# A change to a kernel

A Trainium2 kernel in Tile. Each change is traced through the code before it is run; then its result is given, and at the end why.

## The inputs

From the reference program:

~~~python
kernel_name = 'mk_recurrent_d1_jaxref_r8_0770d9'
_drawn_inputs = setup_inputs
def setup_inputs(seed: int=0):
    np.random.seed(seed)
    _w = jnp.asarray
    def _L0_attn_setup():
        import jax, jax.numpy as jnp
        import numpy as np
        K_FACTOR = 0.5
        key = jax.random.key(seed)
        k1, k2, k3, k4 = jax.random.split(key, 4)
        B, S, H, I = (1, 256, 512, 1376)
        x = jax.random.normal(k1, (B, S, H), dtype=jnp.float32)
        w_gate = jax.random.normal(k2, (I, H), dtype=jnp.float32) * 0.02
        w_up = jax.random.normal(k3, (I, H), dtype=jnp.float32) * 0.02
        w_down = jax.random.normal(k4, (H, I), dtype=jnp.float32) * 0.02
        return {'x': x, 'w_gate': w_gate, 'w_up': w_up, 'w_down': w_down}
    _L0_attn_in = _L0_attn_setup()
    def _L0_ffn_setup():
        import jax, jax.numpy as jnp
        import numpy as np
        DIM = 512
        INTER = 128
        E = 16
        GROUPS = 4
        LIM = 2
        K = 2
        SHARED_INTER = 2 * INTER
        SCALE = 1.0
        key = jax.random.key(seed)
        ks = jax.random.split(key, 16)
        def n(k, shape, s=0.02):
            return jax.random.normal(k, shape, jnp.float32) * s
        return {'x': jax.random.normal(ks[0], (1, 256, DIM), jnp.float32), 'router_w': n(ks[1], (DIM, E)), 'router_b': n(ks[2], (E,)), 'router_bias': n(ks[3], (E,), 1.0), 'ew1': n(ks[4], (E, DIM, INTER)), 'eb1': n(ks[5], (E, INTER)), 'ew2': n(ks[6], (E, DIM, INTER)), 'eb2': n(ks[7], (E, INTER)), 'ew3': n(ks[8], (E, INTER, DIM)), 'eb3': n(ks[9], (E, DIM)), 'sw1': n(ks[10], (DIM, SHARED_INTER)), 'sb1': n(ks[11], (SHARED_INTER,)), 'sw2': n(ks[12], (DIM, SHARED_INTER)), 'sb2': n(ks[13], (SHARED_INTER,)), 'sw3': n(ks[14], (SHARED_INTER, DIM)), 'sb3': n(ks[15], (DIM,))}
    _L0_ffn_in = _L0_ffn_setup()
    _d = {'L0_attn_x': _L0_attn_in['x'], 'L0_attn_w_gate': _L0_attn_in['w_gate'], 'L0_attn_w_up': _L0_attn_in['w_up'], 'L0_attn_w_down': _L0_attn_in['w_down'], 'L0_ffn_router_w': _L0_ffn_in['router_w'], 'L0_ffn_router_b': _L0_ffn_in['router_b'], 'L0_ffn_router_bias': _L0_ffn_in['router_bias'], 'L0_ffn_ew1': _L0_ffn_in['ew1'], 'L0_ffn_eb1': _L0_ffn_in['eb1'], 'L0_ffn_ew2': _L0_ffn_in['ew2'], 'L0_ffn_eb2': _L0_ffn_in['eb2'], 'L0_ffn_ew3': _L0_ffn_in['ew3'], 'L0_ffn_eb3': _L0_ffn_in['eb3'], 'L0_ffn_sw1': _L0_ffn_in['sw1'], 'L0_ffn_sb1': _L0_ffn_in['sb1'], 'L0_ffn_sw2': _L0_ffn_in['sw2'], 'L0_ffn_sb2': _L0_ffn_in['sb2'], 'L0_ffn_sw3': _L0_ffn_in['sw3'], 'L0_ffn_sb3': _L0_ffn_in['sb3']}
    _x0 = _d['L0_attn_x']
    _d['L0_attn_x'] = jax.random.normal(jax.random.fold_in(jax.random.key(seed), 1), (4, 256, 512), dtype=_x0.dtype)
    del _x0
    return _d
def setup_inputs(seed=0):
    import zlib
    import numpy as np
    out = dict(_drawn_inputs(seed))
    spreads = {}
    factors = {}
    for name, (base, spread) in spreads.items():
        noise = np.random.default_rng([zlib.crc32(name.encode()), seed]).standard_normal(out[name].shape)
        drawn = base * np.exp(spread * noise) if base else spread * noise
        out[name] = jnp.asarray(drawn.astype(out[name].dtype))
    for name, factor in factors.items():
        out[name] = (out[name] * factor).astype(out[name].dtype)
    return out
~~~

## The kernel

This version passes the check below. Parts that the changes do not touch are left out, as marked.

~~~python
from contextlib import ExitStack
import concourse.bass as bass
import concourse.tile as tile
from concourse import mybir
from concourse.bass import ts
from concourse.masks import make_identity
from concourse._compat import with_exitstack
F32 = mybir.dt.float32
F16 = mybir.dt.float16
BF16 = mybir.dt.bfloat16
I32 = mybir.dt.int32
AF = mybir.ActivationFunctionType
ALU = mybir.AluOpType
AX = mybir.AxisListType
PSUM = bass.MemoryType.PSUM
DRAM = bass.MemoryType.DRAM
P = 128
H = 512
HC = H // P
I = 1376
IC = (I + P - 1) // P
K_DROP = I // 2
N_TOK = 1024
HALF = 512
TPH = HALF // P
E = 16
NG = 4
EPG = E // NG
NCH = E + 2
# ... lines 30 to 37 stand in the diff
    wg: bass.AP,
    wu: bass.AP,
    wd: bass.AP,
    wexp: bass.AP,
    bcols: bass.AP,
    b3: bass.AP,
    rw: bass.AP,
    rb: bass.AP,
    rbias: bass.AP,
    out: bass.AP,
):
    nc = tc.nc
    const = ctx.enter_context(tc.tile_pool(name="const", bufs=1))
    big = ctx.enter_context(tc.tile_pool(name="big", bufs=1))
    rows = ctx.enter_context(tc.tile_pool(name="rows", bufs=1))
    work = ctx.enter_context(tc.tile_pool(name="work", bufs=2))
    small = ctx.enter_context(tc.tile_pool(name="small", bufs=2))
    route = ctx.enter_context(tc.tile_pool(name="route", bufs=1))
    dram = ctx.enter_context(tc.tile_pool(name="dram", bufs=2, space=DRAM))
    ps = ctx.enter_context(tc.tile_pool(name="ps", bufs=4, space=PSUM))
    ps_y = ctx.enter_context(tc.tile_pool(name="ps_y", bufs=4, space=PSUM))
    def psum(name):
        return ps.tile([P, 512], F32, tag="mm", name=name)
    NT = N_TOK // P
    x_sb = big.tile([P, NT, H], F32, tag="x", name="x_sb")
    for t in range(NT):
        nc.sync.dma_start(x_sb[:, t, :], x[ts(t, P), :])
    wg_sb = big.tile([P, HC, I], F32, tag="wg", name="wg_sb")
    for c in range(HC):
        nc.sync.dma_start(wg_sb[:, c, :], wg[ts(c, P), :])
    rw_sb = const.tile([P, HC, E], F32, tag="rw", name="rw_sb")
    nc.gpsimd.dma_start(rw_sb, rw)
    rb_sb = const.tile([P, E], F32, tag="rb", name="rb_sb")
    nc.gpsimd.dma_start(rb_sb, rb.partition_broadcast(P))
    rbias_sb = const.tile([P, E], F32, tag="rbias", name="rbias_sb")
    nc.gpsimd.dma_start(rbias_sb, rbias.partition_broadcast(P))
    bcols_sb = const.tile([P, 2 * NCH], F32, tag="bcols", name="bcols_sb")
    nc.gpsimd.dma_start(bcols_sb, bcols)
    b3_sb = const.tile([E + 1, H], F32, tag="b3", name="b3_sb")
    nc.gpsimd.dma_start(b3_sb, b3)
    wu_sb = big.tile([P, HC, I], F32, tag="wu", name="wu_sb")
    wd_sb = big.tile([P, IC, H], F32, tag="wd", name="wd_sb")
    def load_down_weights():
        for c in range(HC):
            nc.gpsimd.dma_start(wu_sb[:, c, :], wu[ts(c, P), :])
        full = I // P
        nc.gpsimd.dma_start(
            wd_sb[:, :full, :], wd[: full * P, :].rearrange("(c p) h -> p c h", p=P)
        )
        nc.gpsimd.dma_start(wd_sb[: I - full * P, full, :], wd[full * P :, :])
    ident = const.tile([P, P], F32, tag="ident", name="ident")
    make_identity(nc, ident)
    eps_sb = const.tile([P, 1], F32, tag="eps", name="eps_sb")
    nc.vector.memset(eps_sb, EPS)
    order = const.tile([P, E], F32, tag="order", name="order")
    nc.gpsimd.iota(
        order, [[-1, E]], base=E, channel_multiplier=0, allow_small_or_imprecise_dtypes=True
    )
    ones = const.tile([P, I], BF16, tag="ones", name="ones")
    nc.gpsimd.memset(ones, 1.0)
    xnT = big.tile([P, HC, N_TOK], F32, tag="xnT", name="xnT")
    mv = const.tile([P, NT, 2], F32, tag="mv", name="mv")
    rstd = const.tile([P, NT], F32, tag="rstd", name="rstd")
    def layernorm(half):
        t0 = half * TPH
        for t in range(t0, t0 + TPH):
            st = small.tile([P, 6], F32, tag="st", name=f"st{t}")
            nc.vector.bn_stats(st, x_sb[:, t, :])
# ... lines 106 to 108 left out
        ve = small.tile([P, TPH], F32, tag="ve", name=f"ve{half}")
        nc.vector.tensor_single_scalar(ve, var, EPS, ALU.add)
        sd = small.tile([P, TPH], F32, tag="sd", name=f"sd{half}")
        nc.scalar.activation(sd, var, AF.Sqrt, bias=eps_sb)
# ... lines 113 to 119 left out
        for t in range(t0, t0 + TPH):
            xn = work.tile([P, H], F32, tag="h", name=f"xn{t}", bufs=3)
# ... lines 122 to 124 left out
            pt = psum(f"pt{t}")
# ... lines 126 to 128 left out
    def bc(ap, n):
        return ap.unsqueeze(2).to_broadcast([P, TPH, n])
    def top2(v, n, tag):
        w = order[:, E - n :].unsqueeze(1).to_broadcast([P, TPH, n])
        marks = []
        for step in range(2):
            m = route.tile([P, TPH], F32, tag="tm", name=f"tm{tag}{step}")
            nc.vector.tensor_reduce(m, v, AX.X, ALU.max)
            pr = route.tile([P, TPH, n], F32, tag=f"pr{n}", name=f"pr{tag}{step}")
            nc.vector.tensor_tensor(pr, v, bc(m, n), ALU.is_equal)
            nc.vector.tensor_tensor(pr, pr, w, ALU.mult)
            f = route.tile([P, TPH], F32, tag="tf", name=f"tf{tag}{step}")
            nc.vector.tensor_reduce(f, pr, AX.X, ALU.max)
            oh = route.tile([P, TPH, n], F32, tag=f"oh{n}_{step}", name=f"oh{tag}{step}")
            nc.vector.tensor_tensor(oh, pr, bc(f, n), ALU.is_equal)
            marks.append(oh)
            if step == 0:
                v2 = route.tile([P, TPH, n], F32, tag=f"v2{n}", name=f"v2{tag}")
                nc.vector.scalar_tensor_tensor(v2, oh, NEG, v, ALU.mult, ALU.add)
                v = v2
        both = route.tile([P, TPH, n], F32, tag=f"both{n}", name=f"both{tag}")
        nc.vector.tensor_add(both, marks[0], marks[1])
        return both
    def router(half):
        t0 = half * TPH
# ... lines 154 to 164 left out
        lg = route.tile([P, TPH, E], F32, tag="lg", name=f"lg{half}")
# ... lines 166 to 168 left out
        mx = route.tile([P, TPH], F32, tag="mx", name=f"mx{half}")
        nc.vector.tensor_reduce(mx, lg, AX.X, ALU.max)
        nc.vector.tensor_tensor(lg, lg, bc(mx, E), ALU.subtract)
        sc = route.tile([P, TPH, E], F32, tag="sc", name=f"sc{half}")
        nc.scalar.activation(sc, lg, AF.Exp)
        sm = route.tile([P, TPH], F32, tag="sm", name=f"sm{half}")
# ... lines 175 to 180 left out
        gm = route.tile([P, TPH, NG], F32, tag="gm", name=f"gm{half}")
# ... lines 182 to 184 left out
        keep = top2(gm, NG, f"g{half}")
        nc.vector.tensor_scalar(keep, keep, -1.0, -NEG, ALU.add, ALU.mult)
        mk = route.tile([P, TPH, E], F32, tag="mk", name=f"mk{half}")
# ... lines 188 to 193 left out
        gate = top2(mk, E, f"e{half}")
# ... lines 195 to 207 left out
        for lo, n in COLS:
# ... lines 209 to 223 left out
        def __init__(self, tiles, on_act, name):
            self.tiles, self.on_act, self.name = tiles, on_act, name
            self.cand = small.tile([P, len(tiles)], I32, tag=f"cand{on_act}", name=f"cand{name}")
            nc.vector.memset(self.cand.bitcast(F32), 2.0)
            self.bit = 30
# ... lines 229 to 263 left out
        def finish(self):
            while self.bit >= 0:
                self.step()
            n = len(self.tiles)
            if self.on_act:
                one = small.tile([P, n], I32, tag="one", name=f"one{self.name}")
                nc.vector.memset(one, 1)
                nxt = small.tile([P, n], I32, tag="nxt", name=f"nxt{self.name}")
                nc.vector.tensor_tensor(nxt, self.cand, one, ALU.add)
                cnt = small.tile([P, n], F32, tag="cntx", name=f"cntx{self.name}")
                for i in range(n):
                    self.count(i, cnt[:, i : i + 1], nxt.bitcast(F32)[:, i : i + 1])
                up = small.tile([P, n], I32, tag="up", name=f"up{self.name}")
                nc.vector.tensor_single_scalar(up, cnt, float(K_DROP - 1), ALU.is_le)
                nc.vector.tensor_tensor(self.cand, self.cand, up, ALU.add)
            return self.cand.bitcast(F32)
    def drop_smallest(t, s, a, thr):
        junk = work.tile([P, I], BF16, tag="junk_d", name=f"jl{t}", bufs=1)
        below = small.tile([P, 1], F32, tag="below", name=f"below{t}")
        nc.vector.tensor_scalar(junk, a, thr, None, ALU.is_lt, ALU.add, accum_out=below)
# ... lines 284 to 292 left out
        w = work.tile([P, 3 * H], F32, tag="wexp", name=f"wexp{half}_{e}")
        nc.sync.dma_start(w, wexp[e])
        return w
    def moe(half, gT, gd, each):
        cols = slice(half * HALF, (half + 1) * HALF)
        y = []
        for j in range(TPH):
            py = ps_y.tile([P, H], F32, tag="y", name=f"py{half}_{j}")
            nc.tensor.matmul(py, gT[:, ts(j, P)], b3_sb, start=True, stop=False)
            y.append(py)
        def up(e):
            w = load_expert(half, e)
            gb = None
            if e < E:
                gb = work.tile([P, HALF], F32, tag="gb", name=f"gb{half}_{e}", bufs=3)
                nc.sync.dma_start(gb, gd[e].partition_broadcast(P))
            pa, pb = psum(f"pa{half}_{e}"), psum(f"pb{half}_{e}")
            for k, pk in enumerate((pa, pb)):
                for c in range(HC):
                    nc.tensor.matmul(
                        pk,
                        w[:, k * H + c * P : k * H + (c + 1) * P],
                        xnT[:, c, cols],
                        start=(c == 0),
                        stop=(c == HC - 1),
                    )
            h = work.tile([P, HALF], F32, tag="h", name=f"h{half}_{e}", bufs=3)
            nc.scalar.activation(h, pa, AF.Silu, bias=bcols_sb[:, e : e + 1])
            nc.vector.scalar_tensor_tensor(
                h, pb, bcols_sb[:, NCH + e : NCH + e + 1], h, ALU.add, ALU.mult
            )
            if gb is not None:
                nc.gpsimd.tensor_tensor(h, h, gb, ALU.mult)
            return w, h
# ... lines 327 to 340 left out
        for j in range(TPH):
            gj = work.tile([P, H], F32, tag="g", name=f"g{half}_{j}", bufs=TPH)
            nc.scalar.activation(gj, y[j], AF.Silu)
            g.append(gj)
        return g
    def up_down(t, s, g):
        for lo, n in COLS:
            pu = psum(f"pu{t}_{lo}")
            for c in range(HC):
                nc.tensor.matmul(
                    pu[:, :n],
                    xnT[:, c, ts(t, P)],
                    wu_sb[:, c, lo : lo + n],
                    start=(c == 0),
                    stop=(c == HC - 1),
                )
            nc.vector.tensor_mul(s[:, lo : lo + n], s[:, lo : lo + n], pu[:, :n])
        sT = work.tile([P, IC, P], F32, tag="sT", name=f"sT{t}", bufs=1)
        for c0 in range(0, IC, 4):
            n = min(4, IC - c0)
            pt = psum(f"ps{t}_{c0}")
            for c in range(c0, c0 + n):
                w = min(P, I - c * P)
                nc.tensor.transpose(pt[:w, ts(c - c0, P)], s[:, c * P : c * P + w], ident)
            full = min(n, I // P - c0)
            nc.scalar.copy(
                sT[:, c0 : c0 + full, :],
                pt[:, : full * P].rearrange("p (c n) -> p c n", c=full),
            )
            if full < n:
                w = I - (c0 + full) * P
                nc.scalar.copy(sT[:w, c0 + full, :], pt[:w, ts(full, P)])
        po = psum(f"po{t}")
        for c in range(IC):
            w = min(P, I - c * P)
            nc.tensor.matmul(
                po, sT[:w, c, :], wd_sb[:w, c, :], start=(c == 0), stop=(c == IC - 1)
            )
        nc.vector.tensor_mul(g, po, g)
        nc.gpsimd.tensor_tensor(g, g, x_sb[:, t, :], ALU.add)
        nc.sync.dma_start(out[ts(t, P), :], g)
    for half in range(2):
        layernorm(half)
    load_down_weights()
    routed = [router(half) for half in range(2)]
    S, A = {}, {}
    def half_moe(half):
        t0 = half * TPH
        searches = [
            Search([A[t0], A[t0 + 1]], False, f"d{half}"),
            Search([A[t0 + 2], A[t0 + 3]], True, f"a{half}"),
        ]
        def each(e):
            if e < E:
                for _ in range(2):
                    for q in searches:
                        q.step()
            elif e == E:
                for i, q in enumerate(searches):
                    thr = q.finish()
                    for k in range(2):
                        t = t0 + 2 * i + k
                        drop_smallest(t, S[t], A[t], thr[:, k : k + 1])
        return moe(half, *routed[half], each)
    for t in range(TPH):
        S[t], A[t] = gate_proj(t)
    g0 = half_moe(0)
    for j in range(TPH):
        up_down(j, S[j], g0[j])
        S[TPH + j], A[TPH + j] = gate_proj(TPH + j)
# ... lines 411 to 416 stand in the diff
    def experts(routed, shared):
        sh = shared.reshape(H, 2, P).transpose(1, 0, 2)
        w = np.concatenate([routed, sh], 0)
        return w.reshape(NCH, HC, P, P).transpose(0, 2, 1, 3).reshape(NCH, P, H)
    w3 = np.concatenate([a["L0_ffn_ew3"], a["L0_ffn_sw3"].reshape(2, P, H)], 0)
    wexp = np.concatenate(
        [
            experts(a["L0_ffn_ew1"], a["L0_ffn_sw1"]),
            experts(a["L0_ffn_ew2"], a["L0_ffn_sw2"]),
            w3,
        ],
        2,
    )
    bcols = np.concatenate(
        [
            a["L0_ffn_eb1"],
            a["L0_ffn_sb1"].reshape(2, P),
            a["L0_ffn_eb2"],
            a["L0_ffn_sb2"].reshape(2, P),
        ],
        0,
    ).T
    arrays = {
        "x": a["L0_attn_x"].reshape(N_TOK, H),
        "wg": a["L0_attn_w_gate"].T,
        "wu": a["L0_attn_w_up"].T,
        "wd": a["L0_attn_w_down"].T,
        "wexp": wexp,
        "bcols": bcols,
        "b3": np.concatenate([a["L0_ffn_eb3"], a["L0_ffn_sb3"][None]], 0),
        "rw": a["L0_ffn_router_w"].reshape(HC, P, E).transpose(1, 0, 2),
        "rb": a["L0_ffn_router_b"],
        "rbias": a["L0_ffn_router_bias"],
    }
    return {k: np.ascontiguousarray(v) for k, v in arrays.items()}
def kernel(**inputs):
    import concourse.bacc as _bacc
    import concourse.tile as _tile
    from concourse import mybir as _mybir
    from concourse.bass_utils import run_bass_kernel_spmd as _run
    nc = _bacc.Bacc("TRN2", target_bir_lowering=False, num_devices=1)
    arrays, args = {}, []
    for name, a in _layout(inputs).items():
        arrays[f"in_{name}_dram"] = a
        args.append(
            nc.dram_tensor(f"in_{name}_dram", a.shape, _mybir.dt.from_np(a.dtype), kind="ExternalInput").ap()
        )
    args.append(nc.dram_tensor("out_0_dram", (N_TOK, H), F32, kind="ExternalOutput").ap())
    with _tile.TileContext(nc) as tc:
        swiglu_topk_gated_by_moe_kernel(tc, *args)
    r = _run(nc, [arrays], core_ids=[0])
    return r.results[0]["out_0_dram"].reshape(inputs["L0_attn_x"].shape)
~~~

## The check

Each version is built for the chip and then run in the instruction-level simulator with its race detector on. The run must end, and the outputs must be finite and agree with the reference within bounds. A version can fail by a data race, a semaphore race, a deadlock, NaN or inf, wrong values, a read of memory that it has not written, or a refusal by the build. The simulator fills memory that was never written with NaN and refuses most reads of bytes that still belong to an earlier tile. Tile gives a tile its slot at its first write; tiles of one tag take their slots in the order in which the code first writes them, while other ready work may be reordered; a deadlock over slots is found when the kernel is built. The race detector takes semaphore waits and drains, with what follows from them, as order. Queue order serves between TensorE's matmuls and transposes, except in the row-tile case below; on another engine it does not order a compute instruction's write after an earlier compute instruction's read, whatever the distance. It also counts as data races, when nothing orders them, two engines on one PSUM bank and 32-partition quadrant, reads included; two matmuls from different row tiles of one tiling mode into one bank and quadrant; and two Pool instructions in which different Q7 cores both read or both write the same 16 partitions, the cores being counted from each operand's start partition. A wait on an engine's compute instruction covers its earlier compute instructions. Most reads of SBUF or PSUM bytes last written under another tensor's name are refused, padding included.

## Change 1, to the kernel above

~~~diff
--- before.py
+++ after.py
@@ -30,8 +30,22 @@
 EPS = 1e-5
 NEG = -3.0e38
 COLS = [(0, 512), (512, 512), (1024, I - 1024)]
+AIM = K_DROP + 3.5
+C0 = 0.78
+DENS = 0.6135
+NEAR = 3.6**2
+GAINS = (1.0, 1.0, 0.5, 0.5, 0.5)
+ROW_BUFS = 4
+X_BUFS = 4
+WA = 4 * N_TOK + 14 * P
+SLOTS = 2
+GW = I + E
+A11, A12, A21, A22, S1, S2, S4 = range(7)
+S3 = A21
+AT = {"m1": 0, "m6": 3, "m7": 4, "m5": 6, "c22": 7, "m2": 8, "m3": 9, "m4": 12, "done": 13}
+PERIOD = 7
 @with_exitstack
-def swiglu_topk_gated_by_moe_kernel(
+def general_path(
     ctx: ExitStack,
     tc: tile.TileContext,
     x: bass.AP,
@@ -411,6 +425,747 @@
     g1 = half_moe(1)
     for j in range(TPH):
         up_down(TPH + j, S[TPH + j], g1[j])
+@with_exitstack
+def quick_path(
+    ctx: ExitStack,
+    tc: tile.TileContext,
+    x: bass.AP,
+    wg: bass.AP,
+    wu: bass.AP,
+    wd: bass.AP,
+    wexp: bass.AP,
+    bcols: bass.AP,
+    b3: bass.AP,
+    rw: bass.AP,
+    rb: bass.AP,
+    rbias: bass.AP,
+    out: bass.AP,
+    flag: bass.AP,
+):
+    nc = tc.nc
+    NT = N_TOK // P
+    NP = NT // 2
+    const = ctx.enter_context(tc.tile_pool(name="const", bufs=1))
+    big = ctx.enter_context(tc.tile_pool(name="big", bufs=1))
+    rows = ctx.enter_context(tc.tile_pool(name="rows", bufs=1))
+    work = ctx.enter_context(tc.tile_pool(name="work", bufs=2))
+    small = ctx.enter_context(tc.tile_pool(name="small", bufs=2))
+    route = ctx.enter_context(tc.tile_pool(name="route", bufs=1))
+    ps = ctx.enter_context(tc.tile_pool(name="ps", bufs=8, space=PSUM))
+    def psum(name):
+        return ps.tile([P, 512], F32, tag="mm", name=name)
+    ctx.enter_context(tc.manual_schedule())
+    def load_x(t, again=""):
+        xt = work.tile([P, H], F32, tag="x", name=f"x{again}{t}", bufs=X_BUFS)
+        nc.sync.dma_start(xt, x[ts(t, P), :])
+        return xt
+    wg_sb = big.tile([P, HC * GW], F32, tag="wA", name="wg_sb").rearrange("p (c n) -> p c n", c=HC)
+    wg_v = wg.rearrange("(c p) n -> p c n", p=P)
+    GQ = GW // 4
+    UQ = I // 4
+    def load_wg(q):
+        hi = min((q + 1) * GQ, I)
+        nc.sync.dma_start(wg_sb[:, :, q * GQ : hi], wg_v[:, :, q * GQ : hi])
+    X = {0: load_x(0)}
+    load_wg(0)
+    X[NP] = load_x(NP)
+    load_wg(2)
+    load_wg(1)
+    nc.sync.dma_start(wg_sb[:, :, I:], rw)
+    load_wg(3)
+    for t in (1, NP + 1):
+        X[t] = load_x(t)
+    zeros = work.tile([P, HALF], F32, tag="m", name="zeros")
+    nc.vector.memset(zeros, 0.0)
+    pw = psum("pw")
+    def warm(n):
+        nc.tensor.matmul(pw[:, :n], zeros[:, :P], zeros[:, :n], start=True, stop=True)
+    for n in (512, 512):
+        warm(n)
+    nc.scalar.activation(zeros[:, :1], zeros[:, :1], AF.Silu)
+    ident = const.tile([P, P], F32, tag="ident", name="ident")
+    make_identity(nc, ident)
+    rb_sb = const.tile([P, E], F32, tag="rb", name="rb_sb")
+    nc.gpsimd.dma_start(rb_sb, rb.partition_broadcast(P))
+    rbias_sb = const.tile([P, E], F32, tag="rbias", name="rbias_sb")
+    nc.gpsimd.dma_start(rbias_sb, rbias.partition_broadcast(P))
+    bcols_sb = const.tile([P, 2 * NCH], F32, tag="bcols", name="bcols_sb")
+    nc.gpsimd.dma_start(bcols_sb, bcols)
+    ones = const.tile([P, P], F32, tag="ones", name="ones")
+    nc.gpsimd.memset(ones, 1.0)
+    def iota(n, step, base, mult, name):
+        v = const.tile([P, n], F32, tag=name, name=name)
+        nc.gpsimd.iota(
+            v, [[step, n]], base=base, channel_multiplier=mult, allow_small_or_imprecise_dtypes=True
+        )
+        return v
+    order = iota(E, -1, E, 0, "order")
+    iota8 = iota(8, 1, K_DROP, 0, "iota8")
+    rowid = iota(3, 1, 3 * P * E, 3, "rowid")
+    expid = iota(1, 0, E, 0, "expid")
+    xs = big.tile([P, 7, 2, HALF], F32, tag="xs", name="xs")
+    mv = const.tile([P, NP, 2, 2], F32, tag="mv", name="mv")
+    rstd = const.tile([P, NP, 2], F32, tag="rstd", name="rstd")
+    def stats(j, k):
+        st = small.tile([P, 6], F32, tag="st", name=f"st{j}_{k}")
+        nc.vector.bn_stats(st, X[j + NP * k])
+        nc.vector.bn_aggr(mv[:, j, k, :], st)
+    def scale(j, k, n):
+        r = rstd[:, j, k : k + n]
+        ve = small.tile([P, n], F32, tag="ve", name=f"ve{j}_{k}")
+        nc.vector.tensor_single_scalar(ve, mv[:, j, k : k + n, 1], EPS, ALU.add)
+        ri = r.bitcast(I32)
+        nc.vector.tensor_single_scalar(ri, ve.bitcast(I32), 1, ALU.logical_shift_right)
+        nc.vector.tensor_scalar(ri, ri, -1.0, float(0x5F3759DF), ALU.mult, ALU.add)
+        q = small.tile([P, n], F32, tag="q", name=f"q{j}_{k}")
+        for _ in range(3):
+            nc.vector.tensor_mul(q, r, r)
+            nc.vector.tensor_mul(q, q, ve)
+            nc.vector.tensor_scalar(q, q, -0.5, 1.5, ALU.mult, ALU.add)
+            nc.vector.tensor_mul(r, r, q)
+    def centred(j, k, scaled=True):
+        xn = work.tile([P, H], F32, tag="xn", name=f"xn{j + NP * k}")
+        mean = mv[:, j, k, 0:1]
+        if scaled:
+            nc.vector.tensor_scalar(
+                xn, X[j + NP * k], mean, rstd[:, j, k : k + 1], ALU.subtract, ALU.mult
+            )
+        else:
+            nc.vector.tensor_scalar(xn, X[j + NP * k], mean, None, ALU.subtract)
+        return xn
+    def turn(j, k, xn):
+        pt = psum(f"pt{j + NP * k}")
+        for c in range(HC):
+            nc.tensor.transpose(pt[:, ts(c, P)], xn[:, ts(c, P)], ident)
+        nc.scalar.copy(
+            xs[:, 2 * k : 2 * k + 2, :, ts(j, P)],
+            pt.rearrange("p (b c n) -> p b c n", b=2, c=2),
+        )
+    def sums(j):
+        def blk(b):
+            return xs[:, b, :, ts(j, P)]
+        nc.vector.tensor_add(blk(S1), blk(A21), blk(A22))
+        nc.vector.tensor_sub(blk(S2), blk(S1), blk(A11))
+        nc.vector.tensor_sub(blk(S3), blk(A11), blk(A21))
+        nc.vector.tensor_sub(blk(S4), blk(A12), blk(S2))
+    def weight_sums(eng, b11, b21, b12, b22, t1, t2, t4):
+        eng.tensor_sub(t1, b12, b11)
+        eng.tensor_sub(t2, b22, t1)
+        eng.tensor_sub(t4, b21, t2)
+        eng.tensor_sub(b12, b22, b12)
+    class Unit:
+        wide = HALF
+        def acc(self, which):
+            return psum(f"p{which}{self.name}")[:, : self.n]
+        def copy(self, which):
+            v = work.tile([P, HALF], F32, tag=which, name=f"{which}{self.name}")[:, : self.n]
+            nc.scalar.copy(v, self.al)
+            return v
+        def m1(self):
+            self.al = self.acc("al")
+            self.mm(self.al, A11, "b11", True)
+            self.m = self.copy("m")
+        def m6(self):
+            self.mm(self.al, S2, "t2", False)
+            self.u = self.copy("u")
+        def m7(self):
+            self.be = self.acc("be")
+            self.mm(self.be, S3, "b12", True)
+        def m5(self):
+            self.mm(self.al, S1, "t1", False)
+            self.v = self.copy("v")
+        def c22(self):
+            self.out22()
+        def m2(self):
+            self.de = self.acc("de")
+            self.mm(self.de, A12, "b21", True)
+            self.out11()
+        def m3(self):
+            self.mm(self.al, S4, "b22", False)
+            self.out12()
+        def m4(self):
+            self.mm(self.be, A22, "t4", False)
+            self.out21()
+        def done(self):
+            pass
+    def mul_acc(acc, terms, first):
+        for i, (a, b) in enumerate(terms):
+            nc.tensor.matmul(
+                acc, a, b, start=first and i == 0, stop=i == len(terms) - 1,
+                skip_group_check=not first,
+            )
+    def tsum(tag, n, name):
+        return big.tile([P, GW], F32, tag=tag, name=name)[:, : 2 * n].rearrange(
+            "p (c n) -> p c n", c=2
+        )
+    def blocks(w, n, names):
+        d = {"b11": w[:, 0:2, :n], "b21": w[:, 2:4, :n], "b12": w[:, 0:2, n:], "b22": w[:, 2:4, n:]}
+        for k in ("t1", "t2", "t4"):
+            d[k] = tsum(k, n, f"{k}{names}")
+        return d
+    KEYS = ("b11", "b21", "b12", "b22", "t1", "t2", "t4")
+    def sum_quarter(d, lo, n, eng):
+        weight_sums(eng, *(d[k][:, :, lo : lo + n] for k in KEYS))
+    lg = route.tile([P, NT, E], F32, tag="lg", name="lg")
+    asum = const.tile([P, NT], F32, tag="asum", name="asum")
+    S, A = {}, {}
+    for j in range(NP):
+        for k in range(2):
+            S[j + NP * k] = rows.tile([P, GW], F32, tag=f"s{j}_{k}", name=f"s{j}_{k}")
+    class Columns(Unit):
+        def __init__(self, name, d, j, q, n, half):
+            self.name, self.d, self.j, self.q, self.n = f"{name}{j}_{q}", d, j, q, n
+            self.top, self.bot = S[j], S[j + NP]
+            self.l, self.r = slice(q * n, (q + 1) * n), slice(half + q * n, half + (q + 1) * n)
+        def mm(self, acc, blk, key, first):
+            lo = self.q * self.n
+            mul_acc(
+                acc,
+                [
+                    (xs[:, blk, c, ts(self.j, P)], self.d[key][:, c, lo : lo + self.n])
+                    for c in range(2)
+                ],
+                first,
+            )
+    class Gate(Columns):
+        def out22(self):
+            nc.vector.tensor_tensor(self.bot[:, self.r], self.be, self.v, ALU.add)
+        def out11(self):
+            nc.vector.tensor_tensor(self.top[:, self.l], self.de, self.m, ALU.add)
+        def out12(self):
+            hi = min(self.r.stop, I)
+            n = hi - self.r.start
+            nc.scalar.activation(self.top[:, self.r.start : hi], self.al[:, :n], AF.Silu)
+            if hi == I:
+                nc.vector.tensor_tensor(lg[:, self.j, :], self.al[:, n:], rb_sb, ALU.add)
+        def out21(self):
+            nc.vector.tensor_tensor(self.bot[:, self.l], self.be, self.u, ALU.add)
+            if self.q:
+                nc.vector.tensor_tensor(lg[:, self.j + NP, :], self.bot[:, I:], rb_sb, ALU.add)
+        def done(self):
+            if self.q:
+                half = GW // 2
+                nc.scalar.activation(self.top[:, :half], self.top[:, :half], AF.Silu)
+                nc.scalar.activation(self.bot[:, :I], self.bot[:, :I], AF.Silu)
+    def gate_plain(t, q):
+        n, j, k = GQ, t % NP, t // NP
+        pz = psum(f"pz{t}_{q}")[:, :n]
+        mul_acc(
+            pz,
+            [
+                (xs[:, 2 * k + c // 2, c % 2, ts(j, P)], wg_sb[:, c, q * n : (q + 1) * n])
+                for c in range(HC)
+            ],
+            True,
+        )
+        hi = min((q + 1) * n, I)
+        w = hi - q * n
+        r = rstd[:, 0, 0:1] if t == 0 else 1.0
+        nc.scalar.activation(S[t][:, q * n : hi], pz[:, :w], AF.Silu, scale=r)
+        if hi == I:
+            if t == 0:
+                nc.vector.scalar_tensor_tensor(
+                    lg[:, t, :], pz[:, w:], r, rb_sb, ALU.mult, ALU.add
+                )
+            else:
+                nc.vector.tensor_tensor(lg[:, t, :], pz[:, w:], rb_sb, ALU.add)
+    bad = const.tile([P, NT + 1], F32, tag="bad", name="bad")
+    def absolute(j):
+        for k in range(2):
+            t = j + NP * k
+            A[t] = rows.tile([P, I], F32, tag="row", name=f"a{t}", bufs=ROW_BUFS)
+            nc.scalar.activation(
+                A[t], S[t][:, :I], AF.Abs, accum_out=asum[:, 2 * j + k : 2 * j + k + 1]
+            )
+            yield
+    def search(j):
+        n, t0 = 2, 2 * j
+        a = [A[j], A[j + NP]]
+        def col(name, m=n):
+            return small.tile([P, m], F32, tag=name, name=f"{name}{j}")
+        total = asum[:, t0 : t0 + n]
+        c = col("c")
+        nc.vector.tensor_single_scalar(c, total, C0 / I, ALU.mult)
+        slope = small.tile([P, len(GAINS), n], F32, tag="slope", name=f"slope{j}")
+        for k, gain in enumerate(GAINS):
+            nc.vector.tensor_single_scalar(
+                slope[:, k, :], total, -gain / (DENS * I * I), ALU.mult
+            )
+        yield
+        d, m = col("d"), col("m_")
+        for k in range(len(GAINS)):
+            junk = work.tile([P, I], BF16, tag="junk", name=f"ja{j}_{k}", bufs=1)
+            nc.scalar.activation(
+                junk, a[0], AF.Sign, bias=c[:, 0:1], scale=-1.0, accum_out=d[:, 0:1]
+            )
+            junk = rows.tile([P, I], F32, tag="w", name=f"jd{j}_{k}")
+            nc.vector.tensor_scalar(
+                junk, a[1], c[:, 1:2], None, ALU.is_lt, ALU.add, accum_out=d[:, 1:2]
+            )
+            yield
+            yield
+            nc.vector.tensor_scalar(d[:, 0:1], d[:, 0:1], 0.5, I / 2 - AIM, ALU.mult, ALU.add)
+            nc.vector.tensor_single_scalar(d[:, 1:2], d[:, 1:2], -AIM, ALU.add)
+            nc.vector.tensor_mul(m, d, d)
+            nc.vector.scalar_tensor_tensor(m, m, NEAR, slope[:, k, :], ALU.is_gt, ALU.mult)
+            nc.vector.tensor_mul(d, d, m)
+            nc.vector.tensor_add(c, c, d)
+            yield
+        cnt = col("cnt")
+        v = small.tile([P, n, 8], F32, tag="v", name=f"v8{j}")
+        for i in range(n):
+            junk = work.tile([P, I], BF16, tag="junk", name=f"jc{j}_{i}", bufs=1)
+            nc.scalar.activation(
+                junk, a[i], AF.Sign, bias=c[:, i : i + 1], scale=-1.0,
+                accum_out=cnt[:, i : i + 1],
+            )
+            w = rows.tile([P, I], F32, tag="w", name=f"w{j}_{i}")
+            nc.vector.scalar_tensor_tensor(
+                w, a[i], c[:, i : i + 1], a[i], ALU.is_lt, ALU.mult
+            )
+            yield
+            nc.vector.max(v[:, i, :], w)
+            yield
+        nc.vector.tensor_scalar(cnt, cnt, 0.5, I / 2, ALU.mult, ALU.add)
+        def b8(ap):
+            return ap.unsqueeze(2).to_broadcast([P, n, 8])
+        hit = small.tile([P, n, 8], F32, tag="hit", name=f"hit{j}")
+        nc.vector.tensor_tensor(
+            hit, iota8.unsqueeze(1).to_broadcast([P, n, 8]), b8(cnt), ALU.is_equal
+        )
+        nc.vector.tensor_mul(hit, hit, v)
+        thr = col("thr")
+        nc.vector.tensor_reduce(thr, hit, AX.X, ALU.add)
+        nc.vector.tensor_tensor(hit, v, b8(thr), ALU.is_gt)
+        over = col("over")
+        nc.vector.tensor_reduce(over, hit, AX.X, ALU.add)
+        nc.vector.scalar_tensor_tensor(over, over, float(K_DROP), cnt, ALU.add, ALU.is_equal)
+        nc.vector.scalar_tensor_tensor(over, thr, 0.0, over, ALU.is_gt, ALU.mult)
+        nc.vector.tensor_scalar(bad[:, t0 : t0 + n], over, -1.0, 1.0, ALU.mult, ALU.add)
+        yield
+        for i in range(n):
+            s = S[j + NP * i][:, :I]
+            nc.vector.scalar_tensor_tensor(
+                s, a[i], thr[:, i : i + 1], s, ALU.is_gt, ALU.mult
+            )
+            yield
+    def bc(ap, n):
+        return ap.unsqueeze(2).to_broadcast([P, NT, n])
+    def top2(v, n, tag):
+        w = order[:, E - n :].unsqueeze(1).to_broadcast([P, NT, n])
+        marks = []
+        for step in range(2):
+            m = route.tile([P, NT], F32, tag="tm", name=f"tm{tag}{step}")
+            nc.vector.tensor_reduce(m, v, AX.X, ALU.max)
+            yield
+            pr = route.tile([P, NT, n], F32, tag=f"pr{n}", name=f"pr{tag}{step}")
+            nc.vector.tensor_tensor(pr, v, bc(m, n), ALU.is_equal)
+            nc.vector.tensor_tensor(pr, pr, w, ALU.mult)
+            f = route.tile([P, NT], F32, tag="tf", name=f"tf{tag}{step}")
+            nc.vector.tensor_reduce(f, pr, AX.X, ALU.max)
+            oh = route.tile([P, NT, n], F32, tag=f"oh{n}_{step}", name=f"oh{tag}{step}")
+            nc.vector.tensor_tensor(oh, pr, bc(f, n), ALU.is_equal)
+            marks.append(oh)
+            yield
+            if step == 0:
+                v2 = route.tile([P, NT, n], F32, tag="lg" if n == E else f"v2{n}", name=f"v2{tag}")
+                nc.vector.scalar_tensor_tensor(v2, oh, NEG, v, ALU.mult, ALU.add)
+                v = v2
+        both = route.tile([P, NT, n], F32, tag=f"both{n}", name=f"both{tag}")
+        nc.vector.tensor_add(both, marks[0], marks[1])
+        return both
+    def scores():
+        mx = route.tile([P, NT], F32, tag="mx", name="mx")
+        nc.vector.tensor_reduce(mx, lg, AX.X, ALU.max)
+        nc.vector.tensor_tensor(lg, lg, bc(mx, E), ALU.subtract)
+        sc = route.tile([P, NT, E], F32, tag="sc", name="sc")
+        nc.scalar.activation(sc, lg, AF.Exp)
+        yield
+        yield
+        sm = route.tile([P, NT], F32, tag="sm", name="sm")
+        nc.vector.tensor_reduce(sm, sc, AX.X, ALU.add)
+        nc.vector.reciprocal(sm, sm)
+        nc.vector.tensor_tensor(sc, sc, bc(sm, E), ALU.mult)
+        nc.vector.tensor_tensor(
+            sc, sc, rbias_sb.unsqueeze(1).to_broadcast([P, NT, E]), ALU.add
+        )
+        return sc
+    slots, mix, routed_w = [], [], []
+    def fetch(part, table, index):
+        nc.gpsimd.indirect_dma_start(
+            out=part, out_offset=None, in_=table,
+            in_offset=bass.IndirectOffsetOnAxis(ap=index, axis=0),
+        )
+    w_rows = wexp.rearrange("e p (k h) -> (e p k) h", k=3)
+    def routing():
+        sc = yield from scores()
+        yield
+        gm = route.tile([P, NT, NG], F32, tag="gm", name="gm")
+        nc.vector.tensor_reduce(
+            gm, sc.rearrange("p t (g e) -> p t g e", g=NG), AX.X, ALU.max
+        )
+        keep = yield from top2(gm, NG, "g")
+        nc.vector.tensor_scalar(keep, keep, -1.0, -NEG, ALU.add, ALU.mult)
+        mk = route.tile([P, NT, E], F32, tag="mk", name="mk")
+        nc.vector.tensor_tensor(
+            mk.rearrange("p t (g e) -> p (t g) e", g=NG),
+            sc.rearrange("p t (g e) -> p (t g) e", g=NG),
+            keep.rearrange("p t g -> p (t g)").unsqueeze(2).to_broadcast([P, NT * NG, EPG]),
+            ALU.add,
+        )
+        yield
+        both = yield from top2(mk, E, "e")
+        for _ in range(3):
+            yield
+        pc = psum("pc")
+        nc.tensor.matmul(
+            pc[:, : NT * E], ones, both.rearrange("p t e -> p (t e)"), start=True, stop=True
+        )
+        yield
+        yield
+        use = route.tile([P, E], F32, tag="use", name="use")
+        nc.vector.tensor_reduce(
+            use, pc[:, : NT * E].rearrange("p (t e) -> p e t", t=NT), AX.X, ALU.add
+        )
+        nc.vector.scalar_tensor_tensor(use, use, 0.0, order, ALU.is_gt, ALU.mult)
+        first = route.tile([P, 8], F32, tag="first", name="first")
+        nc.vector.max(first, use)
+        nc.vector.tensor_single_scalar(
+            bad[:, NT : NT + 1], first[:, SLOTS : SLOTS + 1], 0.0, ALU.is_gt
+        )
+        back = route.tile([P, SLOTS], F32, tag="back", name="back")
+        nc.vector.tensor_single_scalar(back, first[:, :SLOTS], -3.0 * P, ALU.mult)
+        wrow = route.tile([P, SLOTS, 3], I32, tag="wrow", name="wrow")
+        for j in range(SLOTS):
+            nc.vector.tensor_scalar(wrow[:, j, :], rowid, back[:, j : j + 1], None, ALU.add)
+        grow = route.tile([P, SLOTS], I32, tag="grow", name="grow")
+        nc.vector.tensor_scalar(
+            grow, first[:, :SLOTS], -1.0, expid[:, 0:1], ALU.mult, ALU.add
+        )
+        for j in range(SLOTS):
+            w = w12(f"r{j}")
+            for k in range(2):
+                fetch(w[:, ts(k, H)], w_rows, wrow[:, j, k : k + 1])
+            routed_w.append(w)
+        for j in range(SLOTS):
+            b3r = work.tile([P, H], F32, tag="xn", name=f"b3r{j}")
+            fetch(b3r, b3, grow[:, j : j + 1])
+            b = route.tile([P, 2], F32, tag=f"bs{j}", name=f"bs{j}")
+            gs = route.tile([P, NT], F32, tag=f"gs{j}", name=f"gs{j}")
+            slots.append((wrow[:, j, 2:3], b))
+            mix.append((gs, b3r))
+        yield
+        gates = both
+        nc.vector.tensor_mul(gates, both, sc)
+        for j in range(SLOTS):
+            mark = route.tile([P, E], F32, tag="mark", name=f"mark{j}")
+            nc.vector.tensor_scalar(mark, use, first[:, j : j + 1], None, ALU.is_equal)
+            for k in range(2):
+                tmp = route.tile([P, E], F32, tag="btmp", name=f"btmp{j}{k}")
+                nc.vector.scalar_tensor_tensor(
+                    tmp, bcols_sb[:, k * NCH : k * NCH + E], 1.0, mark, ALU.mult, ALU.mult,
+                    accum_out=slots[j][1][:, k : k + 1],
+                )
+            pick = route.tile([P, NT, E], F32, tag="mk", name=f"pick{j}")
+            nc.vector.tensor_tensor(
+                pick, gates, mark.unsqueeze(1).to_broadcast([P, NT, E]), ALU.mult
+            )
+            nc.vector.tensor_reduce(mix[j][0], pick, AX.X, ALU.add)
+            yield
+    class Up(Columns):
+        def times(self, s, acc, part):
+            nc.vector.tensor_tensor(part, acc, part, ALU.add)
+            nc.gpsimd.tensor_tensor(s, s, part, ALU.mult)
+        def out22(self):
+            self.times(self.bot[:, self.r], self.be, self.v)
+        def out11(self):
+            self.times(self.top[:, self.l], self.de, self.m)
+        def out12(self):
+            s = self.top[:, self.r]
+            nc.vector.tensor_mul(s, s, self.al)
+        def out21(self):
+            self.times(self.bot[:, self.l], self.be, self.u)
+    class Expert(Unit):
+        n = HALF
+        def __init__(self, name, w, b1, b2, i):
+            self.name, self.b1, self.b2, self.i = name, b1, b2, i
+            at = {"b12": 0, "b22": 1, "b11": 2, "b21": 3, "t1": 4, "t2": 5, "t4": 6}
+            self.d = {
+                k: w[:, 2 * P * i : 2 * P * (i + 1)].rearrange("p (c n) -> p c n", c=2)
+                for k, i in at.items()
+            }
+        def prepare(self):
+            weight_sums(nc.vector, *(self.d[k] for k in KEYS))
+        def mm(self, acc, blk, key, first):
+            mul_acc(acc, [(self.d[key][:, c, :], xs[:, blk, c, :]) for c in range(2)], first)
+        def out22(self):
+            self.ht, self.hb = hid[self.i][:, :HALF], hid[self.i][:, HALF:]
+            nc.vector.tensor_tensor(self.v, self.be, self.v, ALU.add)
+            nc.scalar.activation(self.hb, self.v, AF.Silu, bias=self.b1)
+        def out11(self):
+            nc.vector.scalar_tensor_tensor(self.m, self.de, self.b2, self.m, ALU.add, ALU.add)
+        def out12(self):
+            nc.scalar.activation(self.ht, self.al, AF.Silu, bias=self.b1)
+            nc.vector.tensor_mul(self.ht, self.ht, self.m)
+        def out21(self):
+            nc.vector.scalar_tensor_tensor(self.u, self.be, self.b2, self.u, ALU.add, ALU.add)
+            nc.vector.tensor_mul(self.hb, self.hb, self.u)
+    def experts_out(t, g, ex):
+        def down_expert(name, which):
+            py = psum(f"py{name}{t}")
+            mul_acc(py, [(h[:, ts(t, P)], w) for w, h in which], True)
+            return py
+        acc = b3s[0]
+        for gs, b3r in mix:
+            nc.vector.scalar_tensor_tensor(g, b3r, gs[:, t : t + 1], acc, ALU.mult, ALU.add)
+            acc = g
+        py = down_expert("s", ex[:2])
+        nc.vector.tensor_add(g, g, py)
+        yield
+        for j, (gs, b3r) in enumerate(mix):
+            py = down_expert(f"r{j}", ex[2 + j : 3 + j])
+            nc.vector.scalar_tensor_tensor(g, py, gs[:, t : t + 1], g, ALU.mult, ALU.add)
+            yield
+        nc.scalar.activation(g, g, AF.Silu)
+    def turn_product(t, sT):
+        s = S[t]
+        for c0 in range(0, IC, 4):
+            n = min(4, IC - c0)
+            pt = psum(f"ps{t}_{c0}")
+            for c in range(c0, c0 + n):
+                w = min(P, I - c * P)
+                nc.tensor.transpose(pt[:w, ts(c - c0, P)], s[:, c * P : c * P + w], ident)
+            full = min(n, I // P - c0)
+            nc.scalar.copy(
+                sT[:, c0 : c0 + full, :],
+                pt[:, : full * P].rearrange("p (c n) -> p c n", c=full),
+            )
+            if full < n:
+                w = I - (c0 + full) * P
+                nc.scalar.copy(sT[:w, c0 + full, :], pt[:w, ts(full, P)])
+    def finish(t, g, sT, xt, pieces=1):
+        for k in range(pieces):
+            cols = ts(k, H // pieces)
+            po = psum(f"po{t}_{k}")[:, : H // pieces]
+            terms = []
+            for c in range(IC):
+                w = min(P, I - c * P)
+                terms.append((sT[:w, c, :], wd_sb[:w, c, cols]))
+            mul_acc(po, terms, True)
+            nc.vector.tensor_mul(g[:, cols], po, g[:, cols])
+            add = nc.gpsimd if pieces == 1 else nc.vector
+            add.tensor_tensor(g[:, cols], g[:, cols], xt[:, cols], ALU.add)
+            nc.sync.dma_start(out[ts(t, P), cols], g[:, cols])
+    class Filler:
+        def __init__(self):
+            self.jobs, self.credit = [], 0.0
+        def one(self):
+            while self.jobs:
+                try:
+                    next(self.jobs[0])
+                    return
+                except StopIteration:
+                    self.jobs.pop(0)
+        def draw(self, share):
+            self.credit += share
+            while self.credit >= 1:
+                self.credit -= 1
+                self.one()
+        def rest(self):
+            while self.jobs:
+                self.one()
+    V, G = nc.vector, nc.gpsimd
+    filler = Filler()
+    dg = blocks(wg_sb, GW // 2, "g")
+    stats(0, 0)
+    turn(0, 0, centred(0, 0, scaled=False))
+    warm(256)
+    gate_plain(0, 0)
+    scale(0, 0, 1)
+    stats(0, 1)
+    scale(0, 1, 1)
+    x4n = centred(0, 1)
+    gate_plain(0, 2)
+    turn(0, 1, x4n)
+    x0n = centred(0, 0)
+    X[2] = load_x(2)
+    X[NP + 2] = load_x(NP + 2)
+    def w12(name):
+        return big.tile([P, 7 * 2 * P], F32, tag="w12", name=f"w12_{name}", bufs=2)
+    shared_w = [w12("s0"), w12("s1")]
+    for i in range(2):
+        nc.sync.dma_start(shared_w[i][:, : 2 * H], wexp[E + i, :, : 2 * H])
+    wu_sb = big.tile([P, IC * H], F32, tag="wB", name="wu_sb")[:, : HC * I].rearrange(
+        "p (c n) -> p c n", c=HC
+    )
+    for c in range(HC):
+        nc.sync.dma_start(wu_sb[:, c, :], wu[ts(c, P), :])
+    gate_plain(NP, 0)
+    q0 = [dg[k][:, :, :GQ] for k in KEYS]
+    q1 = [dg[k][:, :, GQ:] for k in KEYS]
+    gate_plain(0, 1)
+    gate_plain(NP, 2)
+    weight_sums(V, *q0)
+    gate_plain(0, 3)
+    turn(0, 0, x0n)
+    stats(1, 0)
+    stats(1, 1)
+    scale(1, 0, 2)
+    xa, xb = centred(1, 0), centred(1, 1)
+    gate_plain(NP, 1)
+    turn(1, 0, xa)
+    turn(1, 1, xb)
+    gate_plain(NP, 3)
+    weight_sums(G, *q1)
+    sums(1)
+    sums(0)
+    for t in (3, NP + 3):
+        X[t] = load_x(t)
+    shared = []
+    for i in range(2):
+        e = E + i
+        b1, b2 = bcols_sb[:, e : e + 1], bcols_sb[:, NCH + e : NCH + e + 1]
+        shared.append(Expert(f"s{i}", shared_w[i], b1, b2, i))
+    routed, hid, w3, b3s, du = [], [], [], [], {}
+    def make_routed(i):
+        b = slots[i][1]
+        routed.append(Expert(f"r{i}", routed_w[i], b[:, 0:1], b[:, 1:2], 2 + i))
+        routed[i].prepare()
+    def gate(j, q):
+        return 0.35, lambda: Gate("g", dg, j, q, GQ, GW // 2)
+    def up(j, q):
+        return 0.9, lambda: Up("u", du, j, q, UQ, I // 2)
+    plan = [gate(j, q) for j in range(1, NP) for q in range(2)]
+    g_end = PERIOD * len(plan)
+    plan += [(1.0, lambda: shared[0]), (1.0, lambda: shared[1])]
+    plan += [up(j, q) for j in range(2) for q in range(2)]
+    r_at = PERIOD * len(plan)
+    plan += [(1.0, lambda: routed[0]), (1.0, lambda: routed[1])]
+    plan += [up(j, q) for j in range(2, NP) for q in range(2)]
+    end = PERIOD * len(plan)
+    hooks = {}
+    def at(slot, fn, *args):
+        hooks.setdefault(slot, []).append((fn, args))
+    def bring(j, slot):
+        got = {}
+        at(slot, stats, j, 0)
+        at(slot + 1, stats, j, 1)
+        at(slot + 2, scale, j, 0, 2)
+        for k in range(2):
+            at(slot + 4 + k, lambda k=k: got.update({k: centred(j, k)}))
+            at(slot + 6 + k, lambda k=k: turn(j, k, got[k]))
+        at(slot + 8, sums, j)
+    bring(2, 2)
+    bring(3, 16)
+    at(g_end - 4, shared[0].prepare)
+    at(g_end + 2, shared[1].prepare)
+    def after_gate():
+        moe = big.tile([P, HC * GW], F32, tag="wA", name="moe")
+        hid.extend(moe[:, ts(i, N_TOK)] for i in range(4))
+        for i in range(2):
+            w3.append(moe[:, 4 * N_TOK + i * H : 4 * N_TOK + (i + 1) * H])
+            nc.sync.dma_start(w3[i], wexp[E + i, :, 2 * H :])
+        du.update(blocks(wu_sb, I // 2, "u"))
+        for q in range(2):
+            sum_quarter(du, q * UQ, UQ, G)
+    at(g_end + 6, after_gate)
+    way = Filler()
+    at(g_end + 6, way.jobs.append, routing())
+    at(r_at - 5, way.rest)
+    at(r_at - 4, make_routed, 0)
+    at(r_at + 2, make_routed, 1)
+    def fetch_w3():
+        w = w12("w3")
+        for i in range(SLOTS):
+            w3.append(w[:, ts(i, H)])
+            fetch(w3[2 + i], w_rows, slots[i][0])
+        b3s.append(w[:, 2 * H : 3 * H])
+        nc.sync.dma_start(b3s[0], b3[E].partition_broadcast(P))
+    at(r_at + 13, fetch_w3)
+    tiles = [j + NP * k for j in range(NP) for k in range(2)]
+    place, y, again = [], {}, {}
+    ahead = 4
+    def begin_y():
+        for k in ("t1", "t2", "t4"):
+            w = big.tile([P, GW], F32, tag=k, name=f"{k}y")
+            place.extend([w[:, :H], w[:, GW // 2 : GW // 2 + H]])
+    def experts(i):
+        t = tiles[i]
+        y[t] = place[i % len(place)]
+        yield from experts_out(t, y[t], list(zip(w3, hid)))
+    at(end - 20, lambda: [again.update({t: load_x(t, "r")}) for t in tiles[:3]])
+    filler.jobs += [absolute(0), search(0), absolute(1), search(1), absolute(2), absolute(3)]
+    lines = {}
+    for slot in range(end + AT["done"] - PERIOD + 1):
+        if slot % PERIOD == 0 and slot < end:
+            share, make = plan[slot // PERIOD]
+            lines[slot] = make()
+        for begun, unit in list(lines.items()):
+            for part, k in AT.items():
+                if begun + k == slot:
+                    getattr(unit, part)()
+        for fn, args in hooks.get(slot, []):
+            fn(*args)
+        if slot == r_at + PERIOD:
+            filler.jobs += [search(2), search(3)]
+        way.one()
+        filler.draw(share)
+    begin_y()
+    wd_sb = big.tile([P, IC * H], F32, tag="wB", name="wd_sb").rearrange("p (c n) -> p c n", c=IC)
+    full = I // P
+    for c0, c1 in ((0, 4), (4, 8), (8, full)):
+        nc.sync.dma_start(
+            wd_sb[:, c0:c1, :], wd[c0 * P : c1 * P, :].rearrange("(c p) h -> p c h", p=P)
+        )
+    nc.sync.dma_start(wd_sb[: I - full * P, full, :], wd[full * P :, :])
+    flat = big.tile([P, 7, 2, HALF], F32, tag="xs", name="sT").rearrange("p b c n -> p (b c n)")
+    sT = [
+        flat[:, i * IC * P : (i + 1) * IC * P].rearrange("p (c n) -> p c n", c=IC)
+        for i in range(5)
+    ]
+    for i in range(ahead):
+        for _ in experts(i):
+            filler.one()
+    turn_product(tiles[0], sT[0])
+    for i, t in enumerate(tiles):
+        if i + 1 < NT:
+            turn_product(tiles[i + 1], sT[(i + 1) % len(sT)])
+        if i + 3 < NT:
+            again[tiles[i + 3]] = load_x(tiles[i + 3], "r")
+        finish(t, y[t], sT[i % len(sT)], again[t], pieces=2 if i == NT - 1 else 1)
+        if i + ahead < NT:
+            for _ in experts(i + ahead):
+                filler.draw(2)
+        if i == NT - 3:
+            filler.rest()
+            worst = small.tile([P, 1], F32, tag="worst", name="worst")
+            nc.vector.tensor_reduce(worst, bad, AX.X, ALU.add)
+            pf = psum("pf")
+            nc.tensor.matmul(pf[:1, :1], worst, ones[:, 0:1], start=True, stop=True)
+            nc.vector.tensor_single_scalar(flag[:1, :], pf[:1, :1], 0.0, ALU.is_gt)
+def swiglu_topk_gated_by_moe_kernel(
+    tc: tile.TileContext,
+    x: bass.AP,
+    wg: bass.AP,
+    wu: bass.AP,
+    wd: bass.AP,
+    wexp: bass.AP,
+    bcols: bass.AP,
+    b3: bass.AP,
+    rw: bass.AP,
+    rb: bass.AP,
+    rbias: bass.AP,
+    out: bass.AP,
+):
+    nc = tc.nc
+    args = (x, wg, wu, wd, wexp, bcols, b3, rw, rb, rbias, out)
+    with ExitStack() as keep:
+        pool = keep.enter_context(tc.tile_pool(name="flag", bufs=1))
+        flag = pool.tile([P, 1], I32, tag="flag", name="flag")
+        quick_path(tc, *args, flag)
+        v = nc.values_load(flag[0:1, 0:1], min_val=0, max_val=1)
+        with tc.If(v > 0):
+            general_path(tc, *args)
 def _layout(inputs):
     import numpy as np
     a = {k: np.asarray(v) for k, v in inputs.items()}
~~~

### Trace

1. The diff in order.
   - Hunk 1 adds constants: `AIM`, `GAINS`, `GW = I + E` = 1392, the block ids `A11..S4`, the slot table `AT`, `PERIOD = 7`. It renames the old kernel `general_path`.
   - Hunk 2 adds `quick_path`:
     - its own pools and an eight-bank PSUM tag `mm`;
     - `manual_schedule`, so instructions stand in written order;
     - single-buffer tags `wA`, `wB`, `xs`, `t1`, `t2`, `t4`, and `w12` with two;
     - small tiles `mv`, `rstd`, `lg`, `asum`, `bad`;
     - Winograd-style block products, a threshold search, a two-expert routing path with indirect DMAs, and the output loop.
   - Its end adds a wrapper that owns `flag`, loads it as a register and runs `general_path` under `tc.If`.

2. Weights. `GQ` = 1392 // 4 = 348. `load_wg(0)` covers 0:348, `load_wg(1)` 348:696, `load_wg(2)` 696:1044, and `load_wg(3)` 1044:1376, since `min(1392, I)` cuts it. Columns 1376:1392 come from `nc.sync.dma_start(wg_sb[:, :, I:], rw)`, with `rw` laid out as [128, 4, 16]. Every column that the last quarter reads therefore has a writer.

3. Is the block algebra right? `t1 = b12-b11`, `t2 = b22-t1`, `t4 = b21-t2`, and last `b12 = b22-b12`. `sums` gives S1 = A21+A22, S2 = S1-A11, S3 = A11-A21 in A21's place, S4 = A12-S2.
   - `al` holds M1, copied to `m`; plus S2·t2 it is copied to `u`; plus S1·t1 it is copied to `v`.
   - `be` holds S3·(b22-b12), and `be+v` is C22.
   - `de+m` is C11; `al` plus S4·b22 is C12; `be` plus A22·t4, plus `u`, is C21.
   - The identities hold, the sign of `t4` being reversed on purpose.

4. Do the later accumulations survive? `start=first and i == 0` is true only on the first matmul into `al`, `be` and `de`. The PSUM page of the Trainium skill says that a matmul without the first flag adds where the bit is set, and that engine reads leave the bits alone. Each accumulator has its own bank from `psum`, so no other group clears its bits.

5. Are raw weights read after being overwritten? `weight_sums(V, *q0)` rewrites `b12[:, :, :348]`, which is columns 696:1044, quarter 2. `gate_plain(0, 2)` and `gate_plain(NP, 2)` both precede it. `weight_sums(G, *q1)` rewrites quarter 3 after `gate_plain(0, 3)` and `gate_plain(NP, 3)`. `sums(0)`, which destroys A21, follows every `gate_plain(NP, ...)`. The order is sound here.

6. The start sequence, with its small operands. The lines are
   `stats(0, 0)`
   `turn(0, 0, centred(0, 0, scaled=False))`
   `warm(256)`
   `gate_plain(0, 0)`
   `scale(0, 0, 1)`.
   - `stats(0, 0)` writes `mv[:, 0, 0, :]` through `bn_aggr`.
   - `centred(..., scaled=False)` uses only `mean` from `mv`, so it needs no `rstd`.
   - `turn` transposes into a bank and copies to `xs[:, 0:2, :, 0:128]`. `ident` comes from `make_identity` above.
   - `warm(256)` reads `zeros`, which is written by the memset and then in column 0 by the Silu.

7. Inside `gate_plain(0, 0)`: t = 0, q = 0, n = 348, j = 0, k = 0. The matmuls read `xs` blocks 0 and 1 at 0:128 and `wg_sb[:, c, 0:348]`. Blocks 0 and 1 cover chunks c = 0..3, all just copied. Then `hi` = 348 and `w` = 348, and
   `r = rstd[:, 0, 0:1] if t == 0 else 1.0`
   `nc.scalar.activation(S[t][:, q * n : hi], pz[:, :w], AF.Silu, scale=r)`.
   So ScalarE takes `rstd[:, 0, 0:1]` as a per-partition operand. Who wrote it?

8. The writers of `rstd`. The tile is created by `rstd = const.tile([P, NP, 2], ...)`, with no memset. Its only writes are in `scale`: `tensor_single_scalar(ri, ve.bitcast(I32), 1, ALU.logical_shift_right)`, the magic-number line and `tensor_mul(r, r, q)`. The calls are `scale(0, 0, 1)`, `scale(0, 1, 1)`, `scale(1, 0, 2)` and the hooks for j = 2 and 3. The first stands directly after `gate_plain(0, 0)`.

9. Could the two be put in the other order? `gate_plain` is a plain function, not a generator: it has no `yield`, so its activation is emitted at the call. `ctx.enter_context(tc.manual_schedule())` precedes it. Even with reordering, a dependency is derived from written order: the read comes first and the write becomes a write after a read. Nothing makes the read wait for a later write. The activation therefore reads 4 bytes per partition that no instruction has written, in a tile that has no slot yet, since its first write is still to come. It is certain on every schedule.

10. Are the sibling calls affected? `gate_plain(0, 2)`, `(0, 1)` and `(0, 3)` follow `scale(0, 0, 1)`, and `gate_plain(NP, ...)` takes 1.0. Only quarter 0 of tile 0 is exposed.

11. Remaining places, briefly.
   - `w12`: `r0` and `r1` take the slots of the shared experts. With PERIOD 7, `g_end` = 42 and `r_at` = 42 + 14 + 28 = 84. The shared units end at 42+13 = 55 and 49+13 = 62. The routing job starts at `g_end + 6` = 48, and its indirect fetches are traced many yields later. The writes must wait for reads. `way.one()` advances one yield per slot: scores gives 2, then 1, `top2` 4, 1, 4, 3, and 2 after the matmul. That is about 17 yields, so the fetches come near slot 65, after 62.
   - `xs` becomes `sT` only after the slot loop, which has issued its last product.
   - `wB` passes from `wu_sb` to `wd_sb` at the same place; its last reader is `Up`'s `b22` or `t4` product inside the loop.

12. The flag. `bad` has nine columns: `search(j)` writes 2j and 2j+1, and `routing` writes column 8. `filler.rest()` precedes the sum, so all nine are written. `flag[:1, :]` is read only at partition 0.

13. Weighing. The block algebra, the weight overwrites, the `w12` handover and the flag close. The read of `rstd[:, 0, 0:1]` by the first activation of `gate_plain(0, 0)`, one line ahead of `scale(0, 0, 1)`, does not close. It is met near the start and on any schedule. The forecast is a refusal for reading memory that was not written. NaN in `S[0]` would be the same fault under another name, and less likely to be the one reported.

Verdict before the run: it reads memory that it has not written, or goes out of bounds (chance of passing: 4 in 100).

### Result

The version read memory that it had not written, or went out of bounds.

~~~text
RuntimeError: Attempt to read data for sbuf tensor rstd_125 (id: 24) accessed memory that's uninitialized
~~~

## Trying a fix

Steps 7 to 9 found this fault. The refused tensor `rstd_125` is the tile `rstd`, read as `scale=r` in `gate_plain(0, 0)` before any `scale` call writes it; the message gives no column. The repair must write `rstd[:, 0, 0:1]` first, so the two calls change places.

~~~diff
--- before.py
+++ after.py
@@ -981,6 +981,6 @@
     turn(0, 0, centred(0, 0, scaled=False))
     warm(256)
+    scale(0, 0, 1)
     gate_plain(0, 0)
-    scale(0, 0, 1)
     stats(0, 1)
     scale(0, 1, 1)
~~~

`scale(0, 0, 1)` needs only `mv[:, 0, 0, 1]`, which `stats(0, 0)` has written, and leaves `rstd[:, 0, 0:1]` ready for all four quarters of tile 0. The swap adds no tile and no instruction. The other reads of `rstd`, in `centred`, already follow their writers. What remains is a second fault hidden in the long slot loop or output loop, though the handovers of `w12`, `wA` and `xn` count out in order. Chance of passing: 91 in 100.

The patched version passed the check.

The run confirms that writing `rstd` before its first reader ends the refusal, and that no second fault was hidden behind it in the simulator; the patched version was not run on a chip. The patch cures the fault. It gives up no part of the change: the first Silu now waits for `scale(0, 0, 1)`, which it needs, while the matmuls before it take no operand from `rstd`. The printed code shows no other place to mend.

## Why change 1 failed

The deciding rule, that bytes must be written before they are read, comes from the check and its message. Before the change nothing read a normalisation factor early: both `layernorm(half)` calls stood ahead of every `gate_proj`, so no gate product began on rows still to be scaled.

A chip could be harmed as well, by the code: whatever bytes lie in `rstd` would multiply columns 0 to 347 of tile 0 inside the Silu, and the plan's gate units start at j = 1, so none of them recomputes these columns. The flag does not test that scale; it would be set, and `general_path` run, only if a threshold search failed or the routing used more experts than the two of `SLOTS`. Not run.

The trace in hindsight. The forecast was right, and steps 7 to 9 decided it.

One step is partly false. Step 11 says of `wB` that "its last reader is `Up`'s `b22` or `t4` product"; `t4` lives in its own tag through `tsum`, so the last reader of `wB` is the `b22` product in `m3`. The conclusion there is unaffected. The reason in step 12 is also incomplete: `filler` holds only the `absolute` and `search` jobs, so `filler.rest()` covers columns 0 to 7 of `bad`; column 8 is written by `routing`, which `way.one` brings to that line at slot 65. All nine are written, as the step says.

These counts hold: `g_end` 42, `r_at` 84, shared units done at 55 and 62, 17 yields and the fetches at slot 65. The patched version's pass agrees with the closings on weights, `w12` and the flag in the simulator.

To carry over. When a kernel starts work early by folding a normalisation factor into an activation's `scale`, check that the call computing that factor is written before the first call that reads it, for the first tile in particular.
